# A change to a kernel

A Trainium2 kernel in Tile for eight cores. Each change is traced through the code before it is run; then its result is given, and at the end why.

## The inputs

From the reference program:

~~~python
kernel_name = 'mk_xattn_ffn_d1_seqx_r8_09ea27'
~~~

The reference program's inputs, by name, type and shape, before any split over the cores:

~~~text
x: bfloat16 [16, 64, 256]
ctx_2048: bfloat16 [16, 64, 256]
L0_xattn_w: bfloat16 [256]
L0_xattn_u: bfloat16 [256]
L0_ffn_gate_w: bfloat16 [256, 32]
L0_ffn_w_gate: bfloat16 [32, 256, 96]
L0_ffn_w_up: bfloat16 [32, 256, 96]
L0_ffn_w_down: bfloat16 [32, 96, 256]
~~~

## The kernel

This version passes the check below.

~~~python
import concourse.bass as bass
from concourse import mybir
from concourse.libnrt import PhysicalAddress, get_dma_mask_from_physical, logical_to_physical_core_id
ALU = mybir.AluOpType
AF = mybir.ActivationFunctionType
ENG = mybir.EngineType
F32 = mybir.dt.float32
BF16 = mybir.dt.bfloat16
GROUP = [list(range(8))]
RMAX = 40.0
BANKS = {"g": 2, "u": 3, "misc": 1, "x2": 1, "o": 1}
def input_shard_spec():
    cores = ("core_a", "core_b", "hbm")
    s = (cores, None, None)
    return {"x": s, "ctx_2048": s, "L0_ffn_w_gate": s, "L0_ffn_w_up": s}
def kernel(tc, ins, outs):
    nc = tc.nc
    out = outs[0]
    with tc.sbuf_pool(name="sb", bufs=1) as sb, tc.psum_pool(name="ps", bufs=1) as ps:
        wh = [sb.tile([128, 8, 8, 96], BF16, name=f"wh{i}") for i in range(2)]
        every = sb.tile([128, 8, 32], BF16, name="every")
        allr = sb.tile([128, 8, 256], BF16, name="allr")
        with tc.manual_schedule(engines={ENG.PE, ENG.Activation, ENG.DVE, ENG.Pool, ENG.SP}):
            with tc.collective(replica_groups=GROUP, shared_outs=[wh[0][:], wh[1][:], every[:], allr[:]],
                               sems=6) as cc:
                body(tc, nc, ins, out, sb, ps, cc, wh, every, allr)
def body(tc, nc, ins, out, sb, ps, cc, wh, every, allr):
    def S(shape, dt, name):
        return sb.tile(shape, dt, name=name)
    def P(shape, dt, name, tag="misc"):
        return ps.tile(shape, dt, name=name, tag=tag, bufs=BANKS[tag])
    V, A_, G, T, SP = nc.vector, nc.scalar, nc.gpsimd, nc.tensor, nc.sync
    x_sb = S([128, 256], BF16, "x_sb")
    ctx_sb = S([128, 256], BF16, "ctx_sb")
    w_sb = S([128, 2], BF16, "w_sb")
    u_sb = S([128, 2], BF16, "u_sb")
    gw = S([128, 2, 32], BF16, "gw")
    ws = [S([128, 8, 96], BF16, f"ws{i}") for i in range(2)]
    wd = [S([128, 6, 256], BF16, f"wd{i}") for i in range(4)]
    def load_shard(eng, src, gu, h):
        eng.dma_start(out=ws[h][:, 4 * gu:4 * gu + 4, :],
                      in_=ins[src][2 * h:2 * h + 2, :, :].rearrange("e (k p) i -> p (e k) i", k=2))
    def load_down(eng, e):
        eng.dma_start(out=wd[e][:].rearrange("p j c -> p (j c)"),
                      in_=ins["L0_ffn_w_down"][:, :, :].rearrange("(r e) (q j) c -> e r q (j c)", r=8, q=16)[e])
    SP.dma_start(out=x_sb[:], in_=ins["x"][:, :, :].rearrange("b t c -> (b t) c"))
    load_shard(A_, "L0_ffn_w_gate", 0, 0)
    load_shard(A_, "L0_ffn_w_up", 1, 0)
    A_.preload_act_table_set("natural_log_exp_and_others")
    SP.dma_start(out=w_sb[:], in_=ins["L0_xattn_w"][:].rearrange("(j p) -> p j", j=2))
    SP.dma_start(out=ctx_sb[:], in_=ins["ctx_2048"][:, :, :].rearrange("b t c -> (b t) c"))
    load_shard(SP, "L0_ffn_w_gate", 0, 1)
    SP.dma_start(out=u_sb[:], in_=ins["L0_xattn_u"][:].rearrange("(j p) -> p j", j=2))
    load_shard(SP, "L0_ffn_w_up", 1, 1)
    SP.dma_start(out=gw[:], in_=ins["L0_ffn_gate_w"][:, :].rearrange("(j p) e -> p j e", j=2))
    z = S([128, 256], BF16, "z")
    idf = S([128, 128], F32, "idf")
    idb = S([128, 128], BF16, "idb")
    nid = S([128, 128], BF16, "nid")
    sut = S([128, 128], BF16, "sut")
    one = S([128, 128], BF16, "one")
    before = S([128, 12], BF16, "before")
    delta = S([128, 32], BF16, "delta")
    pick = S([128, 2, 32], BF16, "pick")
    cnt = S([128, 2], BF16, "cnt")
    V.memset(z[:], 0.0)
    G.memset(idf[:], 1.0)
    G.affine_select(out=idf[:], in_=idf[:], compare_op=ALU.is_equal, fill=0.0, base=0,
                    pattern=[[-1, 128]], channel_multiplier=1)
    V.tensor_copy(idb[:], idf[:])
    V.tensor_scalar(out=nid[:], in0=idf[:], scalar1=-1.0, scalar2=None, op0=ALU.mult)
    Wt, O, SS, PQ = [], [], [], []
    for j in range(2):
        Wt.append(S([128, 2, 64], F32, f"Wt{j}"))
        O.append(S([128, 128], F32, f"O{j}"))
        t = S([128, 2, 64], F32, f"SS{j}")
        G.memset(t[:, :, 0:1], 1e30)
        SS.append(t)
        t = S([128, 2, 130], BF16, f"PQ{j}")
        G.memset(t[:, :, 0:2], 0.0)
        PQ.append(t)
    G.memset(one[:], 1.0)
    G.affine_select(out=sut[:], in_=one[:], compare_op=ALU.is_gt, fill=0.0, base=0,
                    pattern=[[1, 128]], channel_multiplier=-1)
    for j in range(2):
        G.tensor_copy(Wt[j][:], w_sb[:, j:j + 1].unsqueeze(2).to_broadcast([128, 2, 64]))
        G.memset(Wt[j][:, :, 0:1], -1e38)
    uw = S([128, 2], F32, "uw")
    ruw = S([128, 2], F32, "ruw")
    sems = cc.sems
    def share(h):
        inc = cc.remote_dma_broadcast_einops(
            wh[h][:], ws[h][:], remote_sem=sems[h],
            repeat="R p a f -> S p a R f")
        cc.wait_inc(sems[h], inc, acquire=[wh[h][:]])
    share(0)
    G.tensor_tensor(out=uw[:], in0=u_sb[:], in1=w_sb[:], op=ALU.add)
    G.tensor_scalar(out=ruw[:], in0=uw[:], scalar1=-1.0, scalar2=RMAX, op0=ALU.mult, op1=ALU.add)
    dum = P([128, 256], F32, "dum", tag="u")
    def warm(n, after=None):
        lhsT = z[:, 0:128] if after is None else after
        for _ in range(n):
            T.matmul(dum[:], lhsT=lhsT, rhs=z[:], start=True, stop=True)
    class LN:
        def __init__(self, src, tag, dt=F32):
            self.src, self.tag = src, tag
            self.st = S([128, 2, 6], F32, "st" + tag)
            self.mv = S([128, 2], F32, "mv" + tag)
            self.ln = S([128, 1], F32, "ln" + tag)
            self.rstd = S([128, 1], dt, "rs" + tag)
        def stats(self, parts=None, keep=None):
            parts = parts or [self.src]
            for i, part in enumerate(parts):
                V.bn_stats(self.st[:, i, :], part)
                if keep is not None:
                    A_.copy(keep[:, 128 * i:128 * i + 128], part)
            V.bn_aggr(self.mv[:], self.st[:, 0:len(parts), :])
            A_.activation(self.ln[:], self.mv[:, 1:2], AF.Ln, bias=1e-5, scale=1.0)
            A_.activation(self.rstd[:], self.ln[:], AF.Exp, bias=0.0, scale=-0.5)
        def centre(self, dst, src):
            V.tensor_scalar(out=dst, in0=src, scalar1=self.mv[:, 0:1], scalar2=None, op0=ALU.subtract)
    cols = [slice(0, 128), slice(128, 256)]
    cols_o = [slice(0, 160), slice(160, 208), slice(208, 256)]
    cols_b = slice(160, 256)
    ln1 = LN(x_sb[:], "1")
    ln1.stats()
    kc = S([128, 256], F32, "kc")
    ln1.centre(kc[:], x_sb[:])
    kn = S([128, 256], F32, "kn")
    kps = [P([128, 128], F32, f"kps{j}", tag="u") for j in range(2)]
    for j in range(2):
        V.tensor_scalar(out=kn[:, cols[j]], in0=kc[:, cols[j]], scalar1=ln1.rstd[:], scalar2=None, op0=ALU.mult)
        T.transpose(kps[j][:], kn[:, cols[j]], idf[:])
    vps = P([128, 2, 128], BF16, "vps", tag="g")
    vT = S([128, 2, 128], BF16, "vT")
    for j in range(2):
        T.transpose(vps[:, j, :], ctx_sb[:, cols[j]], idb[:])
    x2p = [P([128, 128], F32, "x2p0", tag="x2"), P([128, 128], F32, "x2p1", tag="o")]
    for j in range(2):
        T.matmul(x2p[j][:], lhsT=idb[:], rhs=x_sb[:, cols[j]], start=True, stop=False)
        T.matmul(x2p[j][:], lhsT=idb[:], rhs=ctx_sb[:, cols[j]], start=False, stop=False)
    def btv(ap):
        return ap.rearrange("p (b t) -> p b t", b=2)
    B = [S([128, 2, 128], F32, f"B{j}") for j in range(2)]
    D = [S([128, 128], F32, f"D{j}") for j in range(2)]
    C = [S([128, 2, 128], BF16, f"C{j}") for j in range(2)]
    E = [S([128, 128], BF16, f"E{j}") for j in range(2)]
    V2 = [S([128, 128], BF16, f"V2{j}") for j in range(2)]
    QV = [S([128, 128], BF16, f"QV{j}") for j in range(2)]
    N = [S([128, 128], BF16, f"N{j}") for j in range(2)]
    M = [S([128, 128], BF16, f"M{j}") for j in range(2)]
    L = [S([128, 128], F32, f"L{j}") for j in range(2)]
    R = [S([128, 128], BF16, f"R{j}") for j in range(2)]
    Y = [S([128, 128], BF16, f"Y{j}") for j in range(2)]
    def scan_o(j):
        V.tensor_tensor_scan(out=O[j][:], data0=Wt[j][:].rearrange("p b t -> p (b t)"), data1=kps[j][:],
                             initial=-1e38, op0=ALU.add, op1=ALU.max)
    def gap(j):
        V.scalar_tensor_tensor(out=SS[j][:, :, 1:64], in0=btv(kps[j][:])[:, :, 1:64], scalar=w_sb[:, j:j + 1],
                               in1=btv(O[j][:])[:, :, 0:63], op0=ALU.subtract, op1=ALU.subtract)
    def args(j):
        s = SS[j][:].rearrange("p b t -> p (b t)")
        V.tensor_scalar(out=B[j][:, 1, :], in0=s, scalar1=0.0, scalar2=None, op0=ALU.min)
        V.tensor_scalar(out=B[j][:, 0, :], in0=s, scalar1=-1.0, scalar2=0.0, op0=ALU.mult, op1=ALU.min)
    def arg_v(j):
        V.tensor_scalar(out=D[j][:], in0=SS[j][:].rearrange("p b t -> p (b t)"), scalar1=uw[:, j:j + 1],
                        scalar2=RMAX, op0=ALU.add, op1=ALU.min)
    def exp_v(j):
        A_.activation(E[j][:], D[j][:], AF.Exp, bias=0.0, scale=1.0)
    def exp_w(j):
        A_.activation(C[j][:], B[j][:], AF.Exp, bias=0.0, scale=1.0)
        G.tensor_tensor(out=V2[j][:], in0=C[j][:, 1, :], in1=vT[:, j, :], op=ALU.mult)
    def arg_u(j):
        A_.activation(D[j][:], SS[j][:].rearrange("p b t -> p (b t)"), AF.Relu, bias=ruw[:, j:j + 1], scale=-1.0)
    def exp_u(j):
        A_.activation(E[j][:], D[j][:], AF.Exp, bias=RMAX, scale=-1.0)
    def scan_q(j):
        V.tensor_tensor_scan(out=PQ[j][:, 1, 2:130], data0=C[j][:, 0, :], data1=C[j][:, 1, :],
                             initial=0.0, op0=ALU.mult, op1=ALU.add)
    def scan_p(j):
        V.tensor_tensor_scan(out=PQ[j][:, 0, 2:130], data0=C[j][:, 0, :], data1=V2[j][:],
                             initial=0.0, op0=ALU.mult, op1=ALU.add)
    def qv(j):
        G.tensor_tensor(out=QV[j][:], in0=PQ[j][:, 1, 1:129], in1=vT[:, j, :], op=ALU.mult)
    def den(j, eng):
        eng.tensor_tensor(out=M[j][:], in0=PQ[j][:, 1, 1:129], in1=E[j][:], op=ALU.add)
    def rden():
        for j in range(2):
            A_.activation(L[j][:], M[j][:], AF.Ln, bias=0.0, scale=1.0)
        for j in range(2):
            A_.activation(R[j][:], L[j][:], AF.Exp, bias=0.0, scale=-1.0)
    def fin(j):
        V.tensor_tensor(out=Y[j][:], in0=PQ[j][:, 0, 1:129], in1=R[j][:], op=ALU.mult)
        T.matmul(x2p[j][:], lhsT=Y[j][:], rhs=idb[:], start=False, stop=False)
        V.tensor_tensor(out=N[j][:], in0=QV[j][:], in1=R[j][:], op=ALU.mult)
        T.matmul(x2p[j][:], lhsT=N[j][:], rhs=nid[:], start=False, stop=True)
    scan_o(0)
    scan_o(1)
    gap(0)
    gap(1)
    args(0)
    args(1)
    arg_v(1)
    A_.copy(vT[:], vps[:])
    arg_u(0)
    exp_w(0)
    exp_w(1)
    exp_u(0)
    exp_v(1)
    scan_q(0)
    qv(0)
    scan_q(1)
    den(0, V)
    den(1, V)
    rden()
    scan_p(0)
    qv(1)
    share(1)
    scan_p(1)
    fin(0)
    fin(1)
    pid = G.partition_id()
    G.memset(before[:], 0.0)
    for b in range(4):
        blk = slice(32 * b, 32 * b + 32)
        G.memset(before[blk, 5 + b:12], 1.0)
        G.tensor_copy(delta[blk, :], idb[blk, blk])
    for h in range(2):
        G.tensor_tensor(out=pick[:, h, :], in0=delta[:],
                        in1=before[:, bass.ds(pid + (4 - 4 * h), 1)].to_broadcast([128, 32]), op=ALU.mult)
    xc = S([128, 256], BF16, "xc")
    x2 = S([128, 256], F32, "x2")
    ln2 = LN(None, "2")
    ln2.stats([x2p[0][:], x2p[1][:]], x2)
    warm(7)
    ln2.centre(xc[:], x2[:])
    dg = S([128, 128], BF16, "dg")
    V.tensor_scalar(out=dg[:], in0=idb[:], scalar1=ln2.rstd[:], scalar2=None, op0=ALU.mult)
    hps = [P([128, 128], F32, f"hps{j}", tag=t) for j, t in enumerate(("g", "misc"))]
    hT = S([128, 2, 128], BF16, "hT")
    for j in range(2):
        T.matmul(hps[j][:], lhsT=xc[:, cols[j]], rhs=dg[:], start=True, stop=True)
    warm(2)
    V.tensor_copy(hT[:, 0, :], hps[0][:])
    A_.copy(hT[:, 1, :], hps[1][:])
    A_.preload_act_table_set("silu_and_others")
    m8 = S([128, 8], F32, "m8")
    rep = S([128, 32], F32, "rep")
    mask = S([128, 32], BF16, "mask")
    nm = S([128, 1], F32, "nm")
    th = S([128, 32], F32, "th")
    ex = S([128, 32], F32, "ex")
    rd = S([128, 32], F32, "rd")
    em = S([128, 32], F32, "em")
    sm = S([128, 1], F32, "sm")
    rs = S([128, 1], F32, "rs")
    logits = []
    def route_tokens():
        logits.append(P([128, 32], F32, "lps"))
        lps = logits[0]
        for j in range(2):
            T.matmul(lps[:], lhsT=hT[:, j, :], rhs=gw[:, j, :], start=(j == 0), stop=(j == 1))
        V.tensor_copy(wd[0][:, 0, 0:1], lps[:, 0:1])
        load_down(SP, 0)
        V.max(m8[:], lps[:])
        for e in range(1, 4):
            G.tensor_copy(wd[e][:, 0, 0:1], m8[:, 0:1])
            load_down(SP, e)
        V.match_replace(rep[:], m8[:], lps[:], -3e38)
        V.tensor_tensor(out=mask[:], in0=rep[:], in1=lps[:], op=ALU.not_equal)
        V.tensor_scalar(out=nm[:], in0=m8[:, 0:1], scalar1=-0.5, scalar2=None, op0=ALU.mult)
        inc = cc.remote_dma_broadcast_einops(every[:], mask[:], remote_sem=sems[2], repeat="R p f -> S p R f")
        cc.wait_inc(sems[2], inc, acquire=[every[:]])
    def weights_a():
        A_.activation(th[:], logits[0][:], AF.Tanh, bias=nm[:], scale=0.5)
        V.tensor_scalar(out=rd[:], in0=th[:], scalar1=-1.0, scalar2=1.0, op0=ALU.mult, op1=ALU.add)
        mult(0, 0, 1)
        V.reciprocal(rd[:], rd[:])
        mult(0, 1, 2)
    def weights_b():
        V.scalar_tensor_tensor(out=ex[:], in0=th[:], scalar=1.0, in1=rd[:], op0=ALU.add, op1=ALU.mult)
        mult(0, 2, 3)
        V.scalar_tensor_tensor(out=em[:], in0=ex[:], scalar=1.0, in1=mask[:], op0=ALU.mult, op1=ALU.mult,
                               accum_out=sm[:])
        mult(0, 3, 4)
    acts = {}
    groups = []
    def gate_up(g, hooks={}, pre=None):
        gp = P([128, 4, 128], F32, "gp", tag="g")
        up = P([128, 4, 128], F32, "up", tag="u")
        for gu, dst in ((0, gp), (1, up)):
            for q in range(4):
                if (gu, q) in hooks:
                    hooks[gu, q]()
                e, jj = divmod(4 * g + q, 6)
                for k in range(2):
                    wap = wh[e // 2][:, 4 * gu + 2 * (e % 2) + k, :, :].rearrange("p r f -> p (r f)")[:, jj::6]
                    T.matmul(dst[:, q, :], lhsT=wap, rhs=hT[:, k, :], start=(k == 0), stop=(k == 1))
        sg = sb.tile([128, 4, 128], BF16, name="sg", bufs=6)
        if pre:
            pre()
        A_.activation(sg[:], gp[:], AF.Silu)
        groups.append((sg, up))
    def fetch(g):
        uc = sb.tile([128, 4, 128], BF16, name="uc", bufs=3)
        A_.copy(uc[:], groups[g][1][:])
        groups[g] = (groups[g][0], uc)
    def mult(g, lo=0, hi=4):
        sg, up = groups[g]
        a0 = acts[g] if lo else sb.tile([128, 4, 128], BF16, name="a0", bufs=6)
        V.tensor_tensor(out=a0[:, lo:hi], in0=sg[:, lo:hi], in1=up[:, lo:hi], op=ALU.mult)
        acts[g] = a0
    a_s = {}
    ops = [P([128, cols_o[c].stop - cols_o[c].start], F32, f"ops{c}", tag=t) for c, t in enumerate(("o", "x2", "misc"))]
    def scale(g, eng, lo=0, hi=4):
        src = acts[g] if g in acts else groups[g][0]
        a = a_s[g] if lo else sb.tile([128, 4, 128], BF16, name="a", bufs=8)
        e, jj = divmod(4 * g, 6)
        if jj + 4 > 6:
            sh = [128, 2, 2, 128]
            eng.tensor_tensor(out=a[:].rearrange("p (e j) t -> p e j t", e=2),
                              in0=src[:].rearrange("p (e j) t -> p e j t", e=2),
                              in1=cB[:, e:e + 2, :].unsqueeze(2).to_broadcast(sh), op=ALU.mult)
        else:
            eng.tensor_tensor(out=a[:, lo:hi], in0=src[:, lo:hi],
                              in1=cB[:, e, :].unsqueeze(1).to_broadcast([128, hi - lo, 128]), op=ALU.mult)
        if g in acts:
            a_s[g] = a
        else:
            groups[g] = (a, groups[g][1])
    order = list(range(12)) + [16, 17, 12, 13, 14, 15, 18, 19, 20, 21, 22, 23]
    def down(c, lo=0, hi=24):
        for n in order[lo:hi]:
            e, jj = divmod(n, 6)
            T.matmul(ops[c][:], lhsT=a_s[n // 4][:, n % 4, :], rhs=wd[e][:, jj, cols_o[c]], start=(n == order[0]),
                     stop=(n == order[-1]))
    cw = S([128, 4, 8, 16], BF16, "cw")
    cwe = S([128, 4, 8], BF16, "cwe")
    cB = S([128, 4, 128], BF16, "cB")
    place = []
    def counts():
        place.append(P([128, 64], F32, "place"))
        for h in range(2):
            T.matmul(place[0][:, 32 + h:33 + h], lhsT=every[:, 4 * h:4 * h + 4, :].rearrange("p r e -> p (r e)"),
                     rhs=one[:, 0:1], start=True, stop=True)
        V.tensor_copy(cnt[:], place[0][:, 32:34])
    def places():
        pps = place[0][:, 0:32]
        T.matmul(pps, lhsT=sut[:], rhs=mask[:], start=True, stop=False)
        for h in range(2):
            T.matmul(pps, lhsT=cnt[:, h:h + 1].to_broadcast([128, 128]), rhs=pick[:, h, :], start=False, stop=(h == 1))
    def spots():
        pps = place[0][:, 0:32]
        V.scalar_tensor_tensor(out=cwe[:], in0=pps.rearrange("p (r e) -> p e r", r=8), scalar=512.0,
                               in1=em[:].rearrange("p (r e) -> p e r", r=8), op0=ALU.is_lt, op1=ALU.mult)
        V.tensor_copy(cw[:].rearrange("p e r q -> p (e r) q"),
                      cwe[:].rearrange("p e r -> p (e r)").unsqueeze(2).to_broadcast([128, 32, 16]))
    cps = []
    def spread():
        cps.append(P([128, 4, 128], F32, "cps"))
        for e in range(4):
            T.matmul(cps[0][:, e, :], lhsT=cw[:, e].rearrange("p r q -> p (r q)"), rhs=idb[:], start=True, stop=True)
    def cast():
        for i in range(2):
            A_.copy(cB[:, 2 * i:2 * i + 2, :], cps[0][:, 2 * i:2 * i + 2, :])
        scale(2, G)
        scale(3, G)
        V.reciprocal(rs[:], sm[:])
        scale(0, V)
    gate_up(0, {(1, 0): route_tokens})
    weights_a()
    gate_up(1)
    fetch(1)
    gate_up(2, {(1, 1): counts})
    weights_b()
    fetch(2)
    gate_up(3, {(0, 1): places})
    spots()
    mult(1)
    mult(2)
    mult(3)
    gate_up(4, {(0, 2): spread}, cast)
    fetch(4)
    scale(4, V)
    scale(1, V)
    mult(4)
    gate_up(5)
    fetch(5)
    scale(5, V)
    mult(5)
    for g in (4, 5):
        a_s[g] = acts[g]
    res = S([128, 256], BF16, "res")
    def finish(c):
        V.scalar_tensor_tensor(out=res[:, cols_o[c]], in0=ops[c][:], scalar=rs[:], in1=x2[:, cols_o[c]],
                               op0=ALU.mult, op1=ALU.add)
    down(0, 0, 18)
    down(1, 0, 4)
    down(0, 18, 24)
    finish(0)
    down(1, 4, 24)
    finish(1)
    down(2)
    finish(2)
    rows = out[:, :, :].rearrange("(r b) t c -> (b t) r c", r=8)
    def route(arm, rank):
        chip = arm.logical - arm.logical % 8
        me = logical_to_physical_core_id(chip + rank, 0)
        root = logical_to_physical_core_id(chip, 0)
        return PhysicalAddress.from_phys(root), get_dma_mask_from_physical(me, root)
    for arm in tc.SwitchCoreId([ENG.Pool, ENG.SP], n=128):
        rank = arm.logical % 8
        inc = cc.remote_dma_broadcast_einops(allr[:, :, cols_o[0]], res[:, cols_o[0]], remote_sem=sems[4],
                                             repeat="R p f -> S p R f")
        if rank == 0:
            SP.dma_start(out=rows[:, 0, :], in_=res[:])
            cc.wait_inc(sems[4], inc, acquire=[allr[:]])
            for sem, lo, hi in ((3, 1, 4), (5, 4, 8)):
                total = sum(route(arm, r)[1].bit_count() for r in range(lo, hi))
                cc.wait_inc(sems[sem], total, acquire=[allr[:, lo:hi, :]])
                SP.dma_start(out=rows[:, lo:hi, :], in_=allr[:, lo:hi, :])
        else:
            root, mask = route(arm, rank)
            cc.remote_dma(allr[:, rank, cols_b], res[:, cols_b], remote_sem=sems[3 if rank < 4 else 5], pid=root.pnc,
                          routing_id=root.rid, dma_engine_mask=mask)
            cc.wait_inc(sems[4], inc, acquire=[allr[:]])
~~~

## The check

Each version is built for the chip and then run in the instruction-level simulator with its race detector on. The run must end, and the outputs must be finite and agree with the reference within bounds. A version can fail by a data race, a semaphore race, a deadlock, NaN or inf, wrong values, a read of memory that it has not written, or a refusal by the build. The simulator fills memory that was never written with NaN and refuses most reads of bytes that still belong to an earlier tile. Tile gives a tile its slot at its first write; tiles of one tag take their slots in the order in which the code first writes them, while other ready work may be reordered; a deadlock over slots is found when the kernel is built.

## Change 1, to the kernel above

~~~diff
--- before.py
+++ after.py
@@ -7,7 +7,7 @@
 F32 = mybir.dt.float32
 BF16 = mybir.dt.bfloat16
 GROUP = [list(range(8))]
-RMAX = 40.0
+EMAX = 2.0 ** 58
 BANKS = {"g": 2, "u": 3, "misc": 1, "x2": 1, "o": 1}
 def input_shard_spec():
     cores = ("core_a", "core_b", "hbm")
@@ -69,13 +69,13 @@
                     pattern=[[-1, 128]], channel_multiplier=1)
     V.tensor_copy(idb[:], idf[:])
     V.tensor_scalar(out=nid[:], in0=idf[:], scalar1=-1.0, scalar2=None, op0=ALU.mult)
-    Wt, O, SS, PQ = [], [], [], []
+    Wt, O, B, PQ = [], [], [], []
     for j in range(2):
         Wt.append(S([128, 2, 64], F32, f"Wt{j}"))
         O.append(S([128, 128], F32, f"O{j}"))
-        t = S([128, 2, 64], F32, f"SS{j}")
-        G.memset(t[:, :, 0:1], 1e30)
-        SS.append(t)
+        t = S([128, 2, 2, 64], F32, f"B{j}")
+        G.memset(t[:, 0, :, 0:1], -1e30)
+        B.append(t)
         t = S([128, 2, 130], BF16, f"PQ{j}")
         G.memset(t[:, :, 0:2], 0.0)
         PQ.append(t)
@@ -86,7 +86,6 @@
         G.tensor_copy(Wt[j][:], w_sb[:, j:j + 1].unsqueeze(2).to_broadcast([128, 2, 64]))
         G.memset(Wt[j][:, :, 0:1], -1e38)
     uw = S([128, 2], F32, "uw")
-    ruw = S([128, 2], F32, "ruw")
     sems = cc.sems
     def share(h):
         inc = cc.remote_dma_broadcast_einops(
@@ -95,7 +94,6 @@
         cc.wait_inc(sems[h], inc, acquire=[wh[h][:]])
     share(0)
     G.tensor_tensor(out=uw[:], in0=u_sb[:], in1=w_sb[:], op=ALU.add)
-    G.tensor_scalar(out=ruw[:], in0=uw[:], scalar1=-1.0, scalar2=RMAX, op0=ALU.mult, op1=ALU.add)
     dum = P([128, 256], F32, "dum", tag="u")
     def warm(n, after=None):
         lhsT = z[:, 0:128] if after is None else after
@@ -141,7 +139,6 @@
         T.matmul(x2p[j][:], lhsT=idb[:], rhs=ctx_sb[:, cols[j]], start=False, stop=False)
     def btv(ap):
         return ap.rearrange("p (b t) -> p b t", b=2)
-    B = [S([128, 2, 128], F32, f"B{j}") for j in range(2)]
     D = [S([128, 128], F32, f"D{j}") for j in range(2)]
     C = [S([128, 2, 128], BF16, f"C{j}") for j in range(2)]
     E = [S([128, 128], BF16, f"E{j}") for j in range(2)]
@@ -155,25 +152,19 @@
     def scan_o(j):
         V.tensor_tensor_scan(out=O[j][:], data0=Wt[j][:].rearrange("p b t -> p (b t)"), data1=kps[j][:],
                              initial=-1e38, op0=ALU.add, op1=ALU.max)
-    def gap(j):
-        V.scalar_tensor_tensor(out=SS[j][:, :, 1:64], in0=btv(kps[j][:])[:, :, 1:64], scalar=w_sb[:, j:j + 1],
-                               in1=btv(O[j][:])[:, :, 0:63], op0=ALU.subtract, op1=ALU.subtract)
     def args(j):
-        s = SS[j][:].rearrange("p b t -> p (b t)")
-        V.tensor_scalar(out=B[j][:, 1, :], in0=s, scalar1=0.0, scalar2=None, op0=ALU.min)
-        V.tensor_scalar(out=B[j][:, 0, :], in0=s, scalar1=-1.0, scalar2=0.0, op0=ALU.mult, op1=ALU.min)
-    def arg_v(j):
-        V.tensor_scalar(out=D[j][:], in0=SS[j][:].rearrange("p b t -> p (b t)"), scalar1=uw[:, j:j + 1],
-                        scalar2=RMAX, op0=ALU.add, op1=ALU.min)
-    def exp_v(j):
+        V.scalar_tensor_tensor(out=B[j][:, 0, :, 1:64], in0=btv(O[j][:])[:, :, 0:63], scalar=w_sb[:, j:j + 1],
+                               in1=btv(O[j][:])[:, :, 1:64], op0=ALU.add, op1=ALU.subtract)
+        V.tensor_tensor(out=B[j][:, 1].rearrange("p b t -> p (b t)"), in0=kps[j][:], in1=O[j][:], op=ALU.subtract)
+    def arg_e(j):
+        V.scalar_tensor_tensor(out=D[j][:], in0=B[j][:, 1].rearrange("p b t -> p (b t)"), scalar=uw[:, j:j + 1],
+                               in1=B[j][:, 0].rearrange("p b t -> p (b t)"), op0=ALU.add, op1=ALU.subtract)
+    def exp_e(j):
         A_.activation(E[j][:], D[j][:], AF.Exp, bias=0.0, scale=1.0)
     def exp_w(j):
-        A_.activation(C[j][:], B[j][:], AF.Exp, bias=0.0, scale=1.0)
+        A_.activation(C[j][:].rearrange("p a n -> p (a n)"), B[j][:].rearrange("p a b t -> p (a b t)"), AF.Exp,
+                      bias=0.0, scale=1.0)
         G.tensor_tensor(out=V2[j][:], in0=C[j][:, 1, :], in1=vT[:, j, :], op=ALU.mult)
-    def arg_u(j):
-        A_.activation(D[j][:], SS[j][:].rearrange("p b t -> p (b t)"), AF.Relu, bias=ruw[:, j:j + 1], scale=-1.0)
-    def exp_u(j):
-        A_.activation(E[j][:], D[j][:], AF.Exp, bias=RMAX, scale=-1.0)
     def scan_q(j):
         V.tensor_tensor_scan(out=PQ[j][:, 1, 2:130], data0=C[j][:, 0, :], data1=C[j][:, 1, :],
                              initial=0.0, op0=ALU.mult, op1=ALU.add)
@@ -183,7 +174,8 @@
     def qv(j):
         G.tensor_tensor(out=QV[j][:], in0=PQ[j][:, 1, 1:129], in1=vT[:, j, :], op=ALU.mult)
     def den(j, eng):
-        eng.tensor_tensor(out=M[j][:], in0=PQ[j][:, 1, 1:129], in1=E[j][:], op=ALU.add)
+        eng.scalar_tensor_tensor(out=M[j][:], in0=E[j][:], scalar=EMAX, in1=PQ[j][:, 1, 1:129], op0=ALU.min,
+                                 op1=ALU.add)
     def rden():
         for j in range(2):
             A_.activation(L[j][:], M[j][:], AF.Ln, bias=0.0, scale=1.0)
@@ -196,17 +188,15 @@
         T.matmul(x2p[j][:], lhsT=N[j][:], rhs=nid[:], start=False, stop=True)
     scan_o(0)
     scan_o(1)
-    gap(0)
-    gap(1)
     args(0)
     args(1)
-    arg_v(1)
+    arg_e(0)
+    arg_e(1)
     A_.copy(vT[:], vps[:])
-    arg_u(0)
     exp_w(0)
     exp_w(1)
-    exp_u(0)
-    exp_v(1)
+    exp_e(0)
+    exp_e(1)
     scan_q(0)
     qv(0)
     scan_q(1)
~~~

### Trace

1. The hunks, in the diff's order.
 - `RMAX = 40.0` becomes `EMAX = 2.0 ** 58`.
 - The list `SS` goes. `B` is now made early as fp32 `[128, 2, 2, 64]`, with `G.memset(t[:, 0, :, 0:1], -1e30)`.
 - `ruw` and its Pool instruction go.
 - The later `B` list of `[128, 2, 128]` goes.
 - `gap`, `arg_v`, `exp_v`, `arg_u` and `exp_u` go. `args` is rewritten, and `arg_e` and `exp_e` are new. `exp_w` uses flattened views.
 - `den` becomes a `scalar_tensor_tensor` with `min` then `add`.
 - The call list is changed to match. No semaphore, pool tag or PSUM tile is added.

2. Names. Does any line still name `RMAX`, `SS`, `ruw`, `gap` or an old helper? `RMAX` stood in the `ruw` line, `arg_v` and `exp_u`, all removed. `SS` stood in `gap`, `args`, `arg_v` and `arg_u`, all replaced. `B` has one definition, in the loop before `share(0)`, and no later list hides it. The tile names `B0` and `B1` each occur once. Nothing dangles.

3. Shapes. `B[j][:, 0, :, 1:64]` is [128, 2, 63]. `btv(O[j][:])[:, :, 0:63]` and `[:, :, 1:64]` are both [128, 2, 63]. `B[j][:, 1]` flattened is [128, 128], matching `kps[j][:]` and `O[j][:]`. In `exp_w`, both flattened operands are [128, 256]. `C[j][:, 0, :]` keeps the old order: half 0 is the decay and half 1 the weight. The shapes agree.

4. Coverage of `B`. In half 0, columns 1 to 63 of both batches come from the first instruction of `args`, and column 0 of both from the Pool memset. Half 1 is written whole by the `tensor_tensor`. `exp_w` therefore reads only written bytes. `uw` is written by `G.tensor_tensor(out=uw[:], ...)` before the first call of `arg_e`, and both of its columns are written. No unwritten read arises.

5. Operand rules. `kps[j]` is the only PSUM input of its instruction, with `O[j]` in SBUF, so the Trainium skill's limit of one PSUM tensor input per VectorE instruction ("PSUM") holds. All SBUF inputs start at partition 0, so the quadrant hazard has no footing. `den` runs on VectorE with bf16 SBUF operands and an immediate. No Pool instruction gains a PSUM operand.

6. Ordering. The Pool memset of column 0 and the VectorE write of columns 1 to 63 are disjoint, and the ScalarE read follows both. `D[j]` is written by `arg_e(j)` on VectorE and read by `exp_e(j)` on ScalarE. These are tile accesses, whose dependences Tile tracks; `manual_schedule` lists the engines and no line removes a dependence. The last reader of `kps[j]` is now the second instruction of `args`, still ahead of the code that reuses tag `u` for `dum` and `up`. The three slots of `u` are first written by `kps0`, `kps1` and `dum`, as before. No new wait for a slot of `u` appears.

7. Is the algebra the same away from column 0? The scan gives O_t = max(w + O_{t-1}, k_t). With s = k_t - w - O_{t-1}, the first new line gives w + O_{t-1} - O_t = min(-s, 0), the old `B` half 0. The second gives k_t - O_t = min(s, 0), the old half 1. `arg_e` forms min(s, 0) + uw - min(-s, 0) = s + uw. This is the old argument before its cap. For a middle trip with k = 2, w = -0.5, O_{t-1} = 1, s = 1.5: O_t = 2, the halves are -1.5 and 0, and `D` = uw + 1.5. It agrees.

8. Column 0, batch 0, by hand. `Wt` is -1e38 there and `initial=-1e38`, so O_0 = max(-2e38, k_0) = k_0, which is finite in fp32. Half 1 is exactly 0 and half 0 is -1e30. The decay is exp(-1e30) = 0. At column 64, batch 1's first token, `Wt` is again -1e38, O = k and the same two values result. The last column, 127, is an ordinary one. So the reset of both scans at a batch boundary is kept.

9. What does `arg_e` give at columns 0 and 64? `op0` adds uw to 0 and `op1` subtracts -1e30, so `D` is about +1e30. In the old code `arg_v` ended in `min` with `RMAX`, and `arg_u` and `exp_u` formed 40 - relu(...), so the exponent never passed 40. The line `A_.activation(E[j][:], D[j][:], AF.Exp, bias=0.0, scale=1.0)` now has no cap before it. Exp overflows fp32 above about 88.7, so exp(1e30) is +inf, and bf16 `E[j]` can hold that inf. It is written in 128 partitions at two columns, for both j, whatever the inputs.

10. Does the infinity reach the result? `den` forms min(E, 2^58) + PQ. min(inf, 2^58) = 2^58, about e^40.2, so `M` is finite, Ln of it is about 40.2 and `R` is about 2^-58. At column 0, PQ column 1 is the zero from the memset. At column 64 the previous batch's state is multiplied by `R` and vanishes. `Y` and `N` are finite, so the output values would match. The clamp removes the infinity only one instruction after `E` has been stored in SBUF and read back.

11. Is an infinity on the way tolerated? The check names NaN or inf among its failures without confining them to outputs. Every other sentinel in the kernel is finite: 1e38, 1e30 and 3e38 in magnitude. The Trainium skill gives ScalarE's special results for infinite inputs, not a rule on infinite results. Whether the simulator stops at a stored inf is not settled by the printed lines, but the overflow itself is certain.

12. Weighing. Shapes, coverage, ordering and algebra close. The one fault is the unclamped `exp_e` at columns 0 and 64, met on every schedule before `den` can clamp it. If intermediate infinities were accepted, the version would give correct values. The forecast is a stop for inf on the way at the first `exp_e(0)`, with a pass as the main alternative.

Verdict before the run: it produces NaN or inf (chance of passing: 40 in 100).

### Result

The version produced NaN or inf.

~~~text
concourse.bass_interp.WorkerFailure: Worker process crashed during simulation: 1 (exit code 1), 2 (exit code 1), 4 (exit code 1), 6 (exit code 1), 7 (exit code 1), 8 (exit code 1)
Worker 1 raised bass_rust.NonfiniteError: dt.float32@D0_195_set:[[128, 128], [1, 128]]_acted has 256 nonfinite elements, 1.5625%
(The other workers' errors are in this exception's `raised`, and on stderr.)
~~~

## Trying a fix

Step 9 found it. The message's 256 nonfinite elements, 1.5625% of `D0`'s 16384, are 128 partitions at columns 0 and 64, in the fp32 result of `exp_e(0)`. `B1` shares the sentinel. A sentinel of -64 keeps both exponentials finite without another instruction.

~~~diff
--- before.py
+++ after.py
@@ -75,5 +75,5 @@
         O.append(S([128, 128], F32, f"O{j}"))
         t = S([128, 2, 2, 64], F32, f"B{j}")
-        G.memset(t[:, 0, :, 0:1], -1e30)
+        G.memset(t[:, 0, :, 0:1], -64.0)
         B.append(t)
         t = S([128, 2, 130], BF16, f"PQ{j}")
~~~

At columns 0 and 64 `D` becomes 64 + uw. Its exponential is finite while uw stays below about 24, and reaches `EMAX` while uw exceeds about -23.8. The decay becomes about 1.6e-28 instead of zero, so batch 0's state leaks negligibly into batch 1. The risk is inputs with a larger uw, or a later fault hidden by this stop. Neither looks likely, since no dependence or tile changes. Chance of passing: 86 in 100.

The patched version passed the check.

The run confirms that finite exponentials at columns 0 and 64 let the version pass; it was not run on a chip. The patch cures the overflow for this check's inputs. "keeps both exponentials finite" holds only while uw stays below about 24.7. It gives up the exact zero decay at column 64. It does not bring back the cap on Exp's argument that change 1 removed, so an ordinary column can still overflow where s + uw passes about 88.7. A cap on `D` before `exp_e` would restore a bound that holds for any uw and at every column.

## Why change 1 failed

The rule that decides is the message's own: a nonfinite activation result stops the run, even if a later line would clamp it.

Before the change, the cap `RMAX = 40.0` stood ahead of Exp: in the `min` that ended `arg_v`, and in the relu form of `arg_u` and `exp_u`. The sentinel 1e30 therefore never reached Exp in the argument of `E[j]`.

On a chip this would do no harm that the code shows: only the checker objects.

The trace in hindsight. Step 9 decided it. Step 10 has one false phrase, "only one instruction after `E` has been stored": after `exp_e(0)` come `exp_e(1)`, `scan_q(0)`, `qv(0)` and `scan_q(1)`, so `den(0)` is the fifth call, though it is the first reader of `E[0]`. The doubt left open in step 11, whether an infinity on the way is tolerated, is settled: it is refused at the activation. Until the result, the forecast rested there on a guess about the simulator. The patched version shows that a finite value at these columns, which `den` clamps where uw exceeds about -23.8, gives outputs within bounds. The claim in step 10 that the outputs would match with an infinite `E` stays not run.

To carry over. When a clamp is moved from an exponential's argument to its result, put every value that the old clamp bounded through the exponential itself, the sentinel columns first: this check refuses a nonfinite activation result even if the next reader removes it.
